# A change to a kernel

A Trainium2 kernel in raw Bass. Each change is traced through the code before it is run; then its result is given, and at the end why.

## The inputs

The reference program's inputs, by name, type and shape:

~~~text
x: float32 [2, 256, 512]
ctx_4096: float32 [2, 512, 512]
L0_attn_Wq: float32 [512, 4096]
L0_attn_bq: float32 [4096]
L0_attn_Wk: float32 [512, 4096]
L0_attn_bk: float32 [4096]
L0_attn_Wv: float32 [512, 4096]
L0_attn_bv: float32 [4096]
L0_attn_Wo: float32 [4096, 512]
L0_attn_bo: float32 [512]
L0_attn_gq: float32 [4096]
L0_attn_gk: float32 [4096]
L0_xattn_x1_scale: float32 [1]
L0_xattn_x1_zp: float32 [1]
L0_xattn_x2_scale: float32 [1]
L0_xattn_x2_zp: float32 [1]
L0_ffn_base_W: float32 [512, 512]
L0_ffn_base_b: float32 [512]
L0_ffn_router_W: float32 [15, 512]
L0_ffn_router_b: float32 [15]
L0_ffn_A: float32 [8, 16, 512]
L0_ffn_B: float32 [8, 512, 16]
L0_ffn_expert_map: int32 [15]
~~~

## The kernel

This version passes the check below. Parts that the changes do not touch are left out, as marked.

~~~python
from contextlib import ExitStack
import concourse.bass as bass
from concourse import mybir
F32 = mybir.dt.float32
F32R = mybir.dt.float32r
BF16 = mybir.dt.bfloat16
I32 = mybir.dt.int32
ALU = mybir.AluOpType
ACT = mybir.ActivationFunctionType
AX = mybir.AxisListType
P = 128
B, S, D = 2, 256, 512
T = B * S
NT = T // P
NC = D // P
SKV = 512
NH, DH = 32, 128
NP = NH // 2
NS = 2 * NH
PW = 2 * DH
INNER = NH * DH
NE, RK, NR = 8, 16, 15
RA = P + NR + 1
EPS_LN, EPS_RMS = 1e-5, 1e-6
ROUND = 12582912.0
WARM_UP = 10
MID = 128.0
QMIN, QMAX = 0.0, 255.0
U1 = 2 * NH
def decoder_layer(nc, x, ctx_t, wk, wq, wv, wo, bk, bq, bv, bo, gk, gq, qscal, ra_w, base_b, router_b, bm_w,
                  expert_map, out):
    st = ExitStack()
    with st:
        def sem(name):
            return st.enter_context(nc.semaphore(name))
        def bank(name, shape, dt=F32):
            return st.enter_context(nc.psum_tensor(name, shape, dt))
        base = (nc.sbuf_base + 63) // 64 * 64
        top = [base]
        def place(name, shape, dt, at=None):
            size = {F32: 4, F32R: 4, BF16: 2, I32: 4}[dt]
            for n in shape[1:]:
                size *= n
            if at is None:
                at = top[0]
                top[0] += (size + 31) // 32 * 32
            return nc.alloc_sbuf_tensor_at(name, shape, dt, offset=at), at
        def here(name, shape, dt, at=None):
            return place(name, shape, dt, at)[0]
        xnt_hi = here("xnt_hi", [P, NC, T], F32R)
        xnt_lo = here("xnt_lo", [P, NC, T], F32R)
        k_all, k_at = place("k_all", [P, NH, T], F32)
        q_all, q_at = place("q_all", [P, NH, T], F32)
        v_hi, vh_at = place("v_hi", [P, 2, NT, PW], F32R)
        v_lo, vl_at = place("v_lo", [P, 2, NT, PW], F32R)
        k_hi = here("k_hi", [P, T], F32R)
        k_lo = here("k_lo", [P, T], F32R)
        q_hi, qh_at = place("q_hi", [P, T], F32R)
        q_lo, ql_at = place("q_lo", [P, T], F32R)
        pt_hi, pt_at = place("pt_hi", [P, 2, S], F32R)
        pt_lo = here("pt_lo", [P, 2, S], F32R)
        o_hi = here("o_hi", [P, T], F32R)
        o_lo = here("o_lo", [P, T], F32R)
        wo_hi = here("wo_hi", [P, D], F32R)
        wo_lo = here("wo_lo", [P, D], F32R)
        raw, raw_at = place("raw", [P, 4, 512], F32)
        probs = here("probs", [P, 2, 2, S], F32, raw_at + 2 * 2048)
        w_hi = here("w_hi", [P, 2, NC * PW], F32R)
        w_lo = here("w_lo", [P, 2, NC * PW], F32R)
        ident = here("ident", [P, P], F32)
        ident_r = here("ident_r", [P, P], F32R)
        ident_b = here("ident_b", [P, P], BF16)
        ones = here("ones", [P, P], F32)
        bk_c = here("bk_c", [P, NH], F32)
        bq_c = here("bq_c", [P, NH], F32)
        bv_c = here("bv_c", [P, NH], F32)
        g_c = here("g_c", [P, NH], F32)
        gq_c = here("gq_c", [P, NH], F32)
        mhalf = here("mhalf", [P, NT], F32)
        ssq = here("ssq", [P, NT], F32)
        rk_t = here("rk_t", [P, NT], F32)
        rq_t = here("rq_t", [P, NT], F32)
        nmax = here("nmax", [P, 2, 2], F32)
        nbias = here("nbias", [P, 2, 2], F32)
        rsum = here("rsum", [P, 2, 2], F32)
        rinv = here("rinv", [P, 2, 2], F32)
        stats = here("stats", [P, NT, 6], F32)
        mv = here("mv", [P, NT, 2], F32)
        vare = here("vare", [P, NT], F32)
        rstd = here("rstd", [P, NT], F32)
        qs_b = here("qs_b", [P, 4], F32)
        qc = here("qc", [P, 8], F32)
        assert top[0] <= nc.sbuf_usable_end, (top[0], nc.sbuf_usable_end)
        half = NT * PW * 4
        acc_k = here("acc_k", [P, T], F32, vh_at + half)
        acc_q = here("acc_q", [P, T], F32, vh_at + half + 2048)
        rkb = here("rkb", [P, T], F32, vl_at + half)
        diag = here("diag", [P, NT, P], F32, vl_at + half + 2048)
        square = here("square", [P, 2, T], F32, pt_at)
        xin = here("xin", [P, NT, D], F32, q_at + (NH - NT) * T * 4)
        KS = T * 4
        ctx_f = here("ctx_f", [P, B * NC, SKV], F32, q_at)
        ctx_k = here("ctx_k", [P, B * NC, SKV], BF16, q_at + 8 * KS)
        xb = here("xb", [P, NT, D], F32, q_at + 12 * KS)
        xb_lo = here("xb_lo", [P, NT, D], F32R, q_at + 12 * KS)
        xb_hi = here("xb_hi", [P, NT, D], F32R, q_at + 16 * KS)
        bo_b = here("bo_b", [P, D], F32, q_at + 20 * KS)
        ctx_kept = nc.dram_tensor("ctx_kept", (P, B * NC, SKV), BF16, kind="Internal").ap()
        x_res = here("x_res", [P, NT, D], F32, k_at)
        rb_b = here("rb_b", [P, NR], F32, k_at + 12 * KS)
        em_i = here("em_i", [P, NR], I32, k_at + 12 * KS + 64)
        bb_b = here("bb_b", [P, D], F32, k_at + 14 * KS)
        bm_f = here("bm_f", [P, D], F32, k_at + 15 * KS)
        ra_f = here("ra_f", [P, NC * RA], F32, k_at + 16 * KS)
        ctx_q = here("ctx_q", [P, B * NC, SKV], BF16, k_at + 18 * KS)
        xn = here("xn", [P, NT, D], F32, q_at)
        q1 = here("q1", [P, NT, D], BF16, q_at + 4 * KS)
        q1t = here("q1t", [P, NT, NC, P], BF16, q_at + 6 * KS)
        corr = here("corr", [P, B, SKV], F32, q_at + 8 * KS)
        hw = here("hw", [P, NT, P], F32, q_at + 10 * KS)
        ones_b = here("ones_b", [P, P], BF16, q_at + 11 * KS)
        small_at = q_at + 12 * KS
        emf = here("emf", [P, NR], F32, small_at)
        onehot = here("onehot", [P, NE, NR], F32, small_at + 128)
        logit = here("logit", [P, NT, NR], F32, small_at + 1024)
        pr = here("pr", [P, NT, NR], F32, small_at + 1536)
        top8 = here("top8", [P, NT, 8], F32, small_at + 2048)
        cut = here("cut", [P, NT, NR], F32, small_at + 2304)
        kept = here("kept", [P, NT, NR], F32, small_at + 2560)
        spread = here("spread", [P, NT, NE, NR], F32, small_at + 3072)
        gate = here("gate", [P, NT, NE], F32, small_at + 5120)
        fsm = here("fsm", [P, 3 * NT], F32, small_at + 5376)
        cs = here("cs", [P, NT], F32, small_at + 5888)
        cm = here("cm", [P, NT], F32, small_at + 5952)
# ... lines 135 to 146 left out
        hwt_lo = here("hwt_lo", [P, NT, P], F32R, ql_at)
        acc = [bank(f"acc{t}", [P, D]) for t in range(NT)]
        p_v = bank("p_v", [P, 2, PW])
        p_s = bank("p_s", [P, 2, S])
# ... lines 151 to 207 left out
        chain = sem("chain")
# ... lines 209 to 236 left out
        low_rank_ready = sem("low_rank_ready")
        max_taken = sem("max_taken")
        router_exp_done = sem("router_exp_done")
        experts_marked = sem("experts_marked")
# ... lines 241 to 246 left out
        def last_halves():
            return [p_flat[NT - 1][:, 0:PW], acc[1][:, 0:PW]]
        def out_parts():
            whole = [(t, slice(0, D), p_flat[t]) for t in range(NT - 1)]
            return whole + [(NT - 1, slice(g * PW, (g + 1) * PW), half) for g, half in enumerate(last_halves())]
        def peeled(n, first, end):
            return isinstance(n, int) and first <= n < end
        def head(a, h):
            return a[:, bass.ds(h, 1), :].rearrange("p a t -> p (a t)")
        def column(a, h):
            return a[:, bass.ds(h, 1)]
        def parts(n):
            return [w[:, n, 0:NC * DH].rearrange("p (c n) -> p c n", c=NC) for w in (w_hi, w_lo)]
        def pair_parts(n):
            return [w[:, n, :].rearrange("p (c n) -> p c n", c=NC) for w in (w_hi, w_lo)]
        block = st.enter_context(nc.Block())
        @block.sync
        def _(sp):
# ... lines 265 to 270 left out
            def load_heads(w, i, before):
                for r in range(4):
                    sp.wait_ge(w_lo_dve, before + 4 * i + r - 3)
                    sp.dma_start(raw[:, r, :], w[bass.ds(4 * i + r, 1)].rearrange("a p n -> (a p) n")
                                 ).then_inc(w_landed[r], 16)
# ... lines 276 to 289 left out
            def load_wv(pair, c, n):
                sp.dma_start(raw[:, n, :], wv[bass.ds(2 * pair + c, 1)].rearrange("a p n -> (a p) n")
                             ).then_inc(w_landed[n], 16)
            def load_wo(h):
                sp.dma_start(raw[:, 1, :], wo[bass.ds(h, 1)].rearrange("a p n -> (a p) n")
                             ).then_inc(w_landed[1], 16)
# ... lines 296 to 298 left out
            def pair_loads(p):
                for j in range(3 if peeled(p, NP - 1, NP) else 4):
                    if peeled(p, 0, 1) and j < 2:
                        sp.wait_ge(w_lo_dve, U1 + 3 + j)
                    else:
                        sp.wait_ge(w_lo_pool, 4 * p + j - 1)
                    if j % 2:
                        load_wo(2 * p + j // 2)
                    else:
                        load_wv(p + 2, j // 2, 0)
# ... lines 309 to 317 left out
            sp.dma_start(bb_b[:], base_b.partition_broadcast(P)).then_inc(base_b_landed, 16)
            sp.dma_start(rb_b[:], router_b.partition_broadcast(P)).then_inc(router_b_landed, 16)
            sp.dma_start(em_i[:], expert_map.partition_broadcast(P)).then_inc(map_landed, 16)
            pair_loads(11)
# ... lines 322 to 332 left out
        def column_sums(pe, b):
            if b == 0:
                pe.wait_ge(ctx_back, 16)
                pe.wait_ge(ones_b_made, 1)
            for c in range(NC):
                mm = pe.matmul(p_flat[1 + b], ones_b[:], ctx_q[:, b * NC + c, :], start=(c == 0), stop=(c == NC - 1))
            mm.then_inc(col_sums_ready, 1)
        def add_column_part(pe, t):
            pe.wait_ge(linear_done, t + 1)
            pe.matmul(acc[t][:], ident[:], corr[:, t // 2, :], start=False, stop=True, skip_group_check=True)
        def transpose_q1(pe, t):
            pe.wait_ge(q1_done, t + 1)
            if t >= 2:
                pe.wait_ge(scaled_done, t - 1)
            for c in range(NC):
                mm = pe.transpose(p_flat[2 + t % 2].bitcast(BF16)[:, c * P:(c + 1) * P],
                                  q1[:, t, c * P:(c + 1) * P], ident_b[:])
            mm.then_inc(q1t_ready, 1)
        def quant_product(pe, t):
            pe.wait_ge(q1t_out, t + 1)
            for c in range(NC):
                pe.matmul(p_flat[t % 2], q1t[:, t, c, :], ctx_q[:, t // 2 * NC + c, :], start=(c == 0),
                          stop=(c == NC - 1))
            for c in range(NC):
                mm = pe.matmul(p_flat[2 + t % 2][:, 511:512], q1t[:, t, c, :], ones_b[:, 0:1],
                               start=(c == 0), stop=(c == NC - 1))
            mm.then_inc(product_ready, 1)
        def transpose_x3(pe, t):
            pe.wait_ge(x3_normed, t + 1)
            for c in range(NC):
                mm = pe.transpose(acc[t][:, c * P:(c + 1) * P], xn[:, t, c * P:(c + 1) * P], ident[:])
            mm.then_inc(x3t_ready, 1)
        def low_rank(pe, t):
# ... lines 366 to 370 left out
            tt = slice(t * P, (t + 1) * P)
            dst = acc[t][:, 0:RA]
            for c in range(NC):
                pe.matmul(dst, xnt_hi[:, c, tt], hi[:, c, :], start=(c == 0), stop=False)
# ... lines 375 to 393 left out
        def _(pe):
# ... lines 395 to 397 left out
            for t in range(NT):
                pe.wait_ge(ln_done, t + 1)
                for c in range(NC):
                    mm = pe.transpose(acc[t][:, c * P:(c + 1) * P], xin[:, t, c * P:(c + 1) * P], ident[:])
                mm.then_inc(xt_ready, 1)
            def project(i, r, before):
# ... lines 404 to 421 left out
            def sum_squares(sums, dst, n):
                pe.wait_ge(summed, n)
                for t in range(NT):
                    mm = pe.matmul(dst[:, t:t + 1], sums[:, t * P:(t + 1) * P], ones[:, 0:1],
                                   start=True, stop=True)
                mm.then_inc(ssq_ready, 1)
# ... lines 428 to 433 left out
            for r in range(4):
                pe.wait_ge(xb_lo_done, r + 1)
                for part in (xb_hi, xb_lo):
                    mm = pe.matmul(acc[r][:], ident_r[:], part[:, r, :], start=(part is xb_hi), stop=False,
                                   skip_group_check=True)
                mm.then_inc(xb_added, 1)
# ... lines 440 to 464 left out
            def transpose_probs(s, b):
                pe.wait_ge(p_normed, s + 1)
                for m in range(2):
                    for a in range(2):
                        mm = pe.transpose(p_t[:, m, a * P:(a + 1) * P],
                                          probs[:, b, a, m * P:(m + 1) * P], ident[:])
                mm.then_inc(pt_ready, 1)
# ... lines 472 to 486 left out
            def project_out(h, b, last):
# ... lines 488 to 495 left out
                for t in (2 * b, 2 * b + 1):
                    tt = slice(t * P, (t + 1) * P)
                    pe.matmul(acc[t][:], oh[:, tt], wh[:], start=False, stop=False, skip_group_check=True)
                    pe.matmul(acc[t][:], ol[:, tt], wh[:], start=False, stop=False, skip_group_check=True)
                    mm = pe.matmul(acc[t][:], oh[:, tt], wl[:], start=False, stop=last,
                                   skip_group_check=True)
                    if last:
# ... lines 503 to 579 left out
            for t in range(NT):
                mm = pe.transpose(acc[0][:, t * P:(t + 1) * P], hw[:, t, :], ident[:])
            mm.then_inc(hwt_ready, 1)
            base_out(pe, 3)
# ... lines 584 to 591 left out
        def _(act):
            def weights_hi(i, r, before, landed):
                u = before + 4 * i + r
                act.wait_ge(w_landed[r], 16 * (landed + i + 1))
                if not peeled(u, 0, 2):
                    act.wait_ge(proj_ready, u - 1)
                act.copy(w_hi[:, r % 2, 0:NC * DH], raw[:, r, :]).then_inc(w_hi_done, 1)
# ... lines 599 to 615 left out
            for t in range(NT):
                act.wait_ge(xt_ready, t + 1)
                act.copy(xnt_hi[:, :, t * P:(t + 1) * P], acc[t][:].rearrange("p (c n) -> p c n", c=NC)
                         ).then_inc(xt_hi, 1)
            weights_hi(0, 1, 0, 0)
# ... lines 621 to 641 left out
            def pair_weights_hi(n, buf, half_, landed):
                act.wait_ge(w_landed[n], 16 * (NH // 2 + landed))
                act.copy(w_hi[:, buf, half_ * 512:(half_ + 1) * 512], raw[:, n, :]).then_inc(w_hi_done, 1)
            def split_k_hi(h):
                act.copy(k_hi[:], head(k_all, h)).then_inc(kq_hi, 1)
            def split_q_hi(h):
                act.copy(q_hi[:], head(q_all, h)).then_inc(kq_hi, 1)
            def v_half_hi(pair, e, par):
                act.wait_ge(v_ready, 2 * pair + e + 1)
                act.copy(v_hi[:, par, 2 * e:2 * e + 2, :], p_v[:]).then_inc(v_hi_done, 1)
            def exps(h, b):
                s = 2 * h + b
                act.wait_ge(nb_done, s + 1)
                for a in range(2):
                    act.activation(probs[:, b, a, :], p_s[:, a, :], ACT.Exp, bias=nbias[:, b, a:a + 1],
                                   scale=rq_t[:, 2 * b + a:2 * b + a + 1], accum_out=rsum[:, b, a:a + 1]
                                   ).then_inc(exp_done, 1)
# ... lines 659 to 672 left out
            def column_part(b):
                act.wait_ge(col_sums_ready, b + 1)
                act.activation(corr[:, b, :], p_flat[1 + b], ACT.Identity, scale=qc[:, 3:4], bias=qc[:, 6:7]
                               ).then_inc(col_part_done, 1)
            def last_out_hi(b):
                act.wait_ge(pv_done, NS - 1 + b)
                cols = slice(b * S, (b + 1) * S)
                act.activation(o_last_hi[:, cols], (p_o[:] if b == 0 else p_flat[0])[:, cols], ACT.Identity,
                               bias=bv_c[:, NH - 1:NH]).then_inc(o_hi_done, 1)
# ... lines 682 to 731 left out
            def linear(t):
                act.wait_ge(coef_ready, t // 2 + 1)
                act.activation(xn[:, t, :], acc[t][:], ACT.Identity, scale=cs[:, t:t + 1], bias=cb[:, t:t + 1]
                               ).then_inc(linear_done, 1)
            def q1_out(t):
                act.wait_ge(q1t_ready, t + 1)
                act.copy(q1t[:, t, :, :].rearrange("p c n -> p (c n)"), p_flat[2 + t % 2].bitcast(BF16)[:, 0:D]
                         ).then_inc(q1t_out, 1)
            def scaled(t):
                act.wait_ge(product_ready, t + 1)
                act.activation(rsd[:, t:t + 1], p_flat[2 + t % 2][:, 511:512], ACT.Copy, scale=qc[:, 5:6]
                               ).then_inc(row_part_done, 1)
                act.wait_ge(row_part_done, t + 1)
                act.activation(xn[:, t, :], p_flat[t % 2], ACT.Identity, scale=qc[:, 2:3], bias=rsd[:, t:t + 1]
                               ).then_inc(scaled_done, 1)
            def normalise(t):
                act.wait_ge(coef_ready, 3 + t)
                act.activation(xn[:, t, :], x_res[:, t, :], ACT.Identity, scale=rstd[:, t:t + 1],
                               bias=cb[:, t:t + 1]).then_inc(x3_normed, 1)
            def x3_hi(t):
                act.wait_ge(x3t_ready, t + 1)
                act.copy(xnt_hi[:, :, t * P:(t + 1) * P], acc[t][:].rearrange("p (c n) -> p c n", c=NC)
                         ).then_inc(x3_hi_done, 1)
            for t in (0, 1):
                linear(t)
            for t in (0, 1):
                q1_out(t)
            for t in (2, 3):
                linear(t)
            for t in (0, 1):
                scaled(t)
            for t in (2, 3):
                q1_out(t)
            normalise(0)
            scaled(2)
            x3_hi(0)
            normalise(1)
            scaled(3)
            x3_hi(1)
            normalise(2)
            normalise(3)
            x3_hi(2)
            x3_hi(3)
            act.wait_ge(max_taken, 1)
            act.activation(pr[:], logit[:], ACT.Exp).then_inc(router_exp_done, 1)
            act.wait_ge(hwt_ready, 1)
            act.copy(hwt_hi[:].rearrange("p t n -> p (t n)"), acc[0][:]).then_inc(hwt_hi_done, 1)
        @block.gpsimd
        def _(pool):
            made = sem("made")
            pool.memset(ident[:], 0.0).then_inc(made, 1)
            pool.memset(mhalf[:], -0.5).then_inc(made, 1)
            pool.memset(ones[:], 1.0).then_inc(made, 1)
            pool.memset(acc_k[:], 0.0).then_inc(made, 1)
            pool.memset(acc_q[:], 0.0).then_inc(made, 1)
            pool.wait_ge(made, 5)
            pool.affine_select(out=ident[:], in_=ident[:], compare_op=ALU.not_equal, fill=1.0, base=0,
                               pattern=[[-1, P]], channel_multiplier=1).then_inc(consts_made, 1)
            for t in range(NT):
                pool.wait_ge(ln_var, t + 1)
                pool.tensor_tensor(rstd[:, t:t + 1], vare[:, t:t + 1], mhalf[:, t:t + 1], ALU.pow
                                   ).then_inc(ln_rstd, 1)
            pool.wait_ge(consts_made, 1)
            pool.tensor_copy(ident_b[:], ident[:]).then_inc(consts_made, 1)
            def add_square(i, r, before, sums):
                u = before + 4 * i + r
                pool.wait_ge(squared, u + 1)
                if not peeled(u, 0, 1):
                    pool.wait_ge(summed, u)
                pool.tensor_tensor(sums[:], sums[:], square[:, r % 2, :], ALU.add).then_inc(summed, 1)
            for r in range(4):
                add_square(0, r, 0, acc_k)
            with pool.Fori(1, NH // 4) as i:
                for r in range(4):
                    add_square(i, r, 0, acc_k)
            pool.wait_ge(ssq_out, 1)
            pool.tensor_tensor(rk_t[:], ssq[:], mhalf[:], ALU.pow).then_inc(rms_done, 1)
            for r in range(4):
                add_square(0, r, NH, acc_q)
            with pool.Fori(1, NH // 4) as i:
                for r in range(4):
                    add_square(i, r, NH, acc_q)
            def chunk_lo(dst, hi, slot, n):
                pool.wait_ge(w_hi_done, U1 + n + 1)
                pool.tensor_tensor(dst, raw[:, slot, :], hi, ALU.subtract).then_inc(w_lo_pool, 1)
            def pair_chunk_lo(buf, half_, slot, n):
                cols = slice(half_ * 512, (half_ + 1) * 512)
                chunk_lo(w_lo[:, buf, cols], w_hi[:, buf, cols], slot, n)
            def split_kq_lo(h):
                pool.wait_ge(kq_hi, 2 * h + 1)
                pool.tensor_tensor(k_lo[:], head(k_all, h), k_hi[:], ALU.subtract).then_inc(kq_lo, 1)
                pool.wait_ge(kq_hi, 2 * h + 2)
                pool.tensor_tensor(q_lo[:], head(q_all, h), q_hi[:], ALU.subtract).then_inc(kq_lo, 1)
            pool.wait_ge(ssq_out, 2)
            pool.tensor_tensor(rq_t[:], ssq[:], mhalf[:], ALU.pow).then_inc(rms_done, 1)
            def mark_experts():
                pool.wait_ge(map_landed, 16)
                pool.tensor_copy(emf[:], em_i[:]).then_inc(made, 1)
                pool.wait_ge(made, 6)
                for e in range(NE):
                    ins = pool.tensor_scalar(onehot[:, e, :], emf[:], float(e), None, ALU.is_equal)
                ins.then_inc(experts_marked, 1)
            def split_low_rank():
                pool.wait_ge(rab_hi_done, 1)
                pool.tensor_tensor(ra_lo[:], ra_f[:], ra_hi[:], ALU.subtract).then_inc(rab_lo_done, 1)
                pool.wait_ge(rab_hi_done, 2)
                pool.tensor_tensor(bm_lo[:], bm_f[:], bm_hi[:], ALU.subtract).then_inc(rab_lo_done, 1)
            def pair(p, par, last=False):
                for j in range(4):
                    h = 2 * p + j // 2
                    if j % 2 == 0 and not (last and j == 2):
                        split_kq_lo(h + 1)
                    if last and j == 3:
                        split_low_rank()
                        break
                    if last and j == 2:
                        pool.wait_ge(wo_last_hi_done, 1)
                        pool.tensor_tensor(wo_last_lo[:], wo_last_f[:], wo_last_hi[:], ALU.subtract
                                           ).then_inc(wo_last_done, 1)
                    if j % 2:
                        chunk_lo(wo_lo[:], wo_hi[:], 1, 4 + 4 * p + j)
                    else:
                        pair_chunk_lo(par, j // 2, 0, 4 + 4 * p + j)
                    if peeled(p, NP - 5, NP - 4) and j == 0:
                        pool.memset(ones_b[:], 1.0).then_inc(ones_b_made, 1)
            pair(0, 0)
            with pool.Fori(0, (NP - 6) // 2) as i:
                pair(2 * i + 1, 1)
                pair(2 * i + 2, 0)
            for p in range(NP - 5, NP - 1):
                pair(p, p % 2)
            pair(NP - 1, 1, last=True)
            for g in range(2):
                pool.wait_ge(var_ready, g + 1)
                pool.tensor_tensor(rstd[:, 2 * g:2 * g + 2], vare[:, 2 * g:2 * g + 2], mhalf[:, 0:2], ALU.pow
                                   ).then_inc(rstd_ready, 1)
            mark_experts()
            for t in range(NT):
                pool.wait_ge(var_ready, 3 + t)
                pool.tensor_tensor(rstd[:, t:t + 1], vare[:, t:t + 1], mhalf[:, 0:1], ALU.pow).then_inc(rstd_ready, 1)
            pool.wait_ge(base_b_landed, 16)
            pool.wait_ge(x3_normed, NT)
            for t in range(NT):
                pool.tensor_tensor(x_res[:, t, :], x_res[:, t, :], bb_b[:], ALU.add).then_inc(base_b_added, 1)
        @block.vector
        def _(dve):
            links = 0
            def link(ins):
                nonlocal links
                links += 1
                ins.then_inc(chain, 1)
                dve.wait_ge(chain, links)
            def later(ins):
                nonlocal links
                links += 1
                ins.then_inc(chain, 1)
                return links
            def done(n):
                dve.wait_ge(chain, n)
            def x_stats(t):
                dve.wait_ge(x_landed[t], 16)
                return later(dve.bn_stats(stats[:, t, :], xin[:, t, :]))
            def aggregate(t, n):
                done(n)
                return later(dve.bn_aggr(mv[:, t, :], stats[:, t, :]))
            def x_variance(t, n):
                done(n)
                dve.tensor_scalar(vare[:, t:t + 1], mv[:, t, 1:2], EPS_LN, None, ALU.add).then_inc(ln_var, 1)
            def normalise_x(t):
                dve.wait_ge(ln_rstd, t + 1)
                dve.tensor_scalar(xin[:, t, :], xin[:, t, :], mv[:, t, 0:1], rstd[:, t:t + 1],
                                  ALU.subtract, ALU.mult).then_inc(ln_done, 1)
            st0 = x_stats(0)
            st1 = x_stats(1)
            ag0 = aggregate(0, st0)
            st2 = x_stats(2)
            x_variance(0, ag0)
            ag1 = aggregate(1, st1)
            st3 = x_stats(3)
            x_variance(1, ag1)
            ag2 = aggregate(2, st2)
            normalise_x(0)
            x_variance(2, ag2)
            ag3 = aggregate(3, st3)
            normalise_x(1)
            x_variance(3, ag3)
            normalise_x(2)
            normalise_x(3)
            def weights_lo(i, r, before):
                dve.wait_ge(w_hi_done, before + 4 * i + r + 1)
                n = r % 2
                dve.tensor_tensor(w_lo[:, n, 0:NC * DH], raw[:, r, :], w_hi[:, n, 0:NC * DH], ALU.subtract
                                  ).then_inc(w_lo_dve, 1)
            def norm_k(i, r):
                h = 4 * i + r
                dve.scalar_tensor_tensor(out=head(k_all, h), in0=head(k_all, h), scalar=column(g_c, h),
                                         in1=rkb[:], op0=ALU.mult, op1=ALU.mult).then_inc(k_normed, 1)
            weights_lo(0, 0, 0)
            for t in range(NT):
                dve.wait_ge(xt_hi, t + 1)
                tt = slice(t * P, (t + 1) * P)
                dve.tensor_tensor(xnt_lo[:, :, tt], acc[t][:].rearrange("p (c n) -> p c n", c=NC),
                                  xnt_hi[:, :, tt], ALU.subtract).then_inc(xt_lo, 1)
            for r in range(1, 4):
                weights_lo(0, r, 0)
            dve.wait_ge(const_landed, 16 * 5)
            link(dve.scalar_tensor_tensor(out=g_c[:], in0=g_c[:], scalar=float(DH) ** -0.5, in1=gq_c[:],
                                          op0=ALU.mult, op1=ALU.mult))
            def quant_constants():
                dve.wait_ge(qs_landed, 16)
                dve.reciprocal(qc[:, 0:1], qs_b[:, 0:1])
                dve.reciprocal(qc[:, 1:2], qs_b[:, 2:3])
                dve.tensor_tensor(qc[:, 2:3], qs_b[:, 0:1], qs_b[:, 2:3], ALU.mult)
                dve.tensor_scalar(qc[:, 3:4], qs_b[:, 1:2], -1.0, MID, ALU.mult, ALU.add)
                link(dve.tensor_scalar(qc[:, 4:5], qs_b[:, 3:4], -1.0, MID, ALU.mult, ALU.add))
                link(dve.tensor_tensor(qc[:, 3:4], qc[:, 3:4], qc[:, 2:3], ALU.mult))
                dve.tensor_tensor(qc[:, 5:6], qc[:, 4:5], qc[:, 2:3], ALU.mult)
                link(dve.scalar_tensor_tensor(out=qc[:, 6:7], in0=qc[:, 4:5], scalar=float(D), in1=qc[:, 3:4],
                                              op0=ALU.mult, op1=ALU.mult))
            def quantise_ctx(g, step):
                n = slice(2 * g, 2 * g + 2)
                c = ctx_f[:, n, :]
                if step == 0:
                    dve.wait_ge(ctx_landed[g], 16)
                    dve.tensor_scalar(c, c, qc[:, 1:2], qs_b[:, 3:4], ALU.mult, ALU.add).then_inc(ctx_step, 1)
                elif step == 1:
                    dve.wait_ge(ctx_step, 2 * g + 1)
                    dve.tensor_scalar(c, c, QMIN, QMAX, ALU.max, ALU.min).then_inc(ctx_step, 1)
                else:
                    dve.wait_ge(ctx_step, 2 * g + 2)
                    dve.tensor_scalar(ctx_k[:, n, :], c, ROUND, ROUND + MID, ALU.add, ALU.subtract
                                      ).then_inc(ctx_quantised, 1)
            def split_x(t, step):
                if step == 0:
                    dve.wait_ge(x_bo_landed, 16 * (NT + 1))
                    dve.tensor_tensor(xb[:, t, :], xb[:, t, :], bo_b[:], ALU.add).then_inc(xb_step, 1)
                elif step == 1:
                    dve.wait_ge(xb_step, 2 * t + 1)
                    dve.tensor_copy(xb_hi[:, t, :], xb[:, t, :]).then_inc(xb_step, 1)
                else:
                    dve.wait_ge(xb_step, 2 * t + 2)
                    dve.tensor_tensor(xb_lo[:, t, :], xb[:, t, :], xb_hi[:, t, :], ALU.subtract
                                      ).then_inc(xb_lo_done, 1)
            for i in range(1, NH // 4):
# ... lines 976 to 985 left out
            def mean_squares(src, n):
                dve.wait_ge(ssq_ready, n)
                dve.tensor_scalar(ssq[:], src[:, 0:NT], 1.0 / INNER, EPS_RMS, ALU.mult, ALU.add
                                  ).then_inc(ssq_out, 1)
            for r in range(3):
# ... lines 991 to 994 left out
            for t in range(NT):
                dve.tensor_scalar(diag[:, t, :], ident[:], rk_t[:, t:t + 1], None, ALU.mult).then_inc(diag_made, 1)
            weights_lo(1, 0, NH)
            dve.wait_ge(rkb_ready, 1)
            link(dve.tensor_copy(rkb[:], p_flat[1]))
            normed = 0
            for u in range(5, NH):
# ... lines 1002 to 1006 left out
            def slot_max(h, b):
                s = 2 * h + b
                dve.wait_ge(scores_ready, s + 1)
                dve.tensor_reduce(nmax[:, b, :], p_s[:], AX.X, ALU.max, negate=True).then_inc(max_done, 1)
                dve.wait_ge(max_done, s + 1)
                dve.tensor_tensor(nbias[:, b, :], nmax[:, b, :], rq_t[:, 2 * b:2 * b + 2], ALU.mult
                                  ).then_inc(nb_done, 1)
            def slot_norm(h, b):
                s = 2 * h + b
                dve.wait_ge(exp_done, 2 * s + 2)
                dve.reciprocal(rinv[:, b, :], rsum[:, b, :]).then_inc(rinv_done, 1)
                dve.wait_ge(rinv_done, s + 1)
                dve.tensor_scalar(probs[:, b, 0, :], probs[:, b, 0, :], rinv[:, b, 0:1], None, ALU.mult)
                dve.tensor_scalar(probs[:, b, 1, :], probs[:, b, 1, :], rinv[:, b, 1:2], None, ALU.mult
                                  ).then_inc(p_normed, 1)
            def v_half_lo(pair, e, par):
                dve.wait_ge(v_hi_done, 2 * pair + e + 1)
                dve.tensor_tensor(v_lo[:, par, 2 * e:2 * e + 2, :], p_v[:], v_hi[:, par, 2 * e:2 * e + 2, :],
                                  ALU.subtract).then_inc(v_lo_done, 1)
            def out_lo(h):
                dve.wait_ge(o_hi_done, h + 1)
                dve.scalar_tensor_tensor(out=o_lo[:], in0=p_o[:], scalar=column(bv_c, h), in1=o_hi[:],
                                         op0=ALU.add, op1=ALU.subtract).then_inc(o_lo_done, 1)
            def first_pairs_lo(n):
                dve.wait_ge(w_hi_done, U1 + n + 1)
                cols = slice(n % 2 * 512, n % 2 * 512 + 512)
                dve.tensor_tensor(w_lo[:, n // 2, cols], raw[:, n % 2, :], w_hi[:, n // 2, cols], ALU.subtract
                                  ).then_inc(w_lo_dve, 1)
            first_pairs_lo(0)
            first_pairs_lo(1)
            dve.wait_ge(kq_hi, 2)
            dve.tensor_tensor(k_lo[:], k_all[:, 0, :], k_hi[:], ALU.subtract).then_inc(kq_lo, 1)
            dve.tensor_tensor(q_lo[:], q_all[:, 0, :], q_hi[:], ALU.subtract).then_inc(kq_lo, 1)
            first_pairs_lo(2)
            v_half_lo(0, 0, 0)
# ... lines 1042 to 1047 left out
            def last_out_lo(b):
                dve.wait_ge(o_hi_done, NH + b)
                cols = slice(b * S, (b + 1) * S)
                dve.scalar_tensor_tensor(out=o_last_lo[:, cols], in0=(p_o[:] if b == 0 else p_flat[0])[:, cols],
                                         scalar=bv_c[:, NH - 1:NH], in1=o_last_hi[:, cols], op0=ALU.add,
                                         op1=ALU.subtract).then_inc(o_lo_done, 1)
            def pair(p, par, last=False):
                for j in range(4):
# ... lines 1056 to 1060 left out
                        out_lo(h - 1)
                    if not end:
                        slot_max(h + b, 1 - b)
                    if end:
                        last_out_lo(0)
                    dve.wait_ge(pt_hi_done, s + 1)
                    dve.tensor_tensor(pt_lo[:], p_t[:], pt_hi[:], ALU.subtract).then_inc(pt_lo_done, 1)
                    if not end:
                        slot_norm(h + b, 1 - b)
                    if b == 1 and not last:
                        v_half_lo(p + 1, j // 2, 1 - par)
            pair(0, 0)
            with dve.Fori(0, (NP - 6) // 2) as i:
                pair(2 * i + 1, 1)
                pair(2 * i + 2, 0)
            for p in range(NP - 5, NP - 1):
                pair(p, p % 2)
            pair(NP - 1, 1, last=True)
            def pair_stats(g):
                for t in (2 * g, 2 * g + 1):
                    dve.wait_ge(x1_ready, t + 1)
                    n = later(dve.bn_stats(stats[:, t, :], acc[t][:]))
                return n
            def pair_variance(g, n):
                t0 = 2 * g
                done(n)
                later(dve.bn_aggr(mv[:, t0, :], stats[:, t0, :]))
                done(later(dve.bn_aggr(mv[:, t0 + 1, :], stats[:, t0 + 1, :])))
                dve.tensor_scalar(vare[:, t0:t0 + 2], mv[:, t0:t0 + 2, 1], EPS_LN, None, ALU.add
                                  ).then_inc(var_ready, 1)
            def pair_coefficients(g):
                a = slice(2 * g, 2 * g + 2)
                dve.wait_ge(rstd_ready, g + 1)
                link(dve.tensor_scalar(cs[:, a], rstd[:, a], qc[:, 0:1], None, ALU.mult))
                link(dve.tensor_tensor(cm[:, a], mv[:, a, 0], cs[:, a], ALU.mult))
                dve.tensor_scalar(cb[:, a], cm[:, a], -1.0, qs_b[:, 1:2], ALU.mult, ALU.add).then_inc(coef_ready, 1)
            def quantise(t0):
                n = [0, 0]
                for k in range(2):
                    t = t0 + k
                    dve.wait_ge(linear_done, t + 1)
                    n[k] = later(dve.tensor_scalar(xn[:, t, :], xn[:, t, :], QMIN, QMAX, ALU.max, ALU.min))
                    if k == 1:
                        done(n[0])
                        dve.tensor_scalar(q1[:, t0, :], xn[:, t0, :], ROUND, ROUND + MID, ALU.add, ALU.subtract
                                          ).then_inc(q1_done, 1)
                done(n[1])
                dve.tensor_scalar(q1[:, t0 + 1, :], xn[:, t0 + 1, :], ROUND, ROUND + MID, ALU.add, ALU.subtract
                                  ).then_inc(q1_done, 1)
            def second_sum(t):
                dve.wait_ge(scaled_done, t + 1)
                dve.tensor_tensor(x_res[:, t, :], acc[t][:], xn[:, t, :], ALU.add).then_inc(x2_done, 1)
            def stats3(t):
                dve.wait_ge(x2_done, t + 1)
                return later(dve.bn_stats(stats[:, t, :], x_res[:, t, :]))
            def variance3(t, n):
                done(n)
                link(dve.bn_aggr(mv[:, t, :], stats[:, t, :]))
                dve.tensor_scalar(vare[:, t:t + 1], mv[:, t, 1:2], EPS_LN, None, ALU.add).then_inc(var_ready, 1)
            def bias3(t):
                dve.wait_ge(rstd_ready, 3 + t)
                dve.scalar_tensor_tensor(out=cb[:, t:t + 1], in0=mv[:, t, 0:1], scalar=-1.0,
                                         in1=rstd[:, t:t + 1], op0=ALU.mult, op1=ALU.mult).then_inc(coef_ready, 1)
            def x3_lo(t):
                dve.wait_ge(x3_hi_done, t + 1)
                tt = slice(t * P, (t + 1) * P)
                dve.tensor_tensor(xnt_lo[:, :, tt], acc[t][:].rearrange("p (c n) -> p c n", c=NC),
                                  xnt_hi[:, :, tt], ALU.subtract).then_inc(x3_lo_done, 1)
            n = pair_stats(0)
            last_out_lo(1)
            pair_variance(0, n)
            pair_coefficients(0)
            n = pair_stats(1)
            pair_variance(1, n)
            quantise(0)
            pair_coefficients(1)
            quantise(2)
            second_sum(0)
            n0 = stats3(0)
            second_sum(1)
            variance3(0, n0)
            n1 = stats3(1)
            bias3(0)
            variance3(1, n1)
            bias3(1)
            second_sum(2)
            x3_lo(0)
            n2 = stats3(2)
            x3_lo(1)
            variance3(2, n2)
            second_sum(3)
            n3 = stats3(3)
            bias3(2)
            variance3(3, n3)
            bias3(3)
            x3_lo(2)
            x3_lo(3)
            dve.wait_ge(router_b_landed, 16)
            for t in range(NT):
                dve.wait_ge(low_rank_ready, t + 1)
                n = later(dve.tensor_tensor(logit[:, t, :], acc[t][:, P:P + NR], rb_b[:], ALU.add))
            done(n)
            def wide(a):
                return a.unsqueeze(2).to_broadcast([P, NT, NR])
            link(dve.tensor_reduce(fsm[:, 0:NT], logit[:], AX.X, ALU.max))
            dve.tensor_tensor(logit[:], logit[:], wide(fsm[:, 0:NT]), ALU.subtract).then_inc(max_taken, 1)
            dve.wait_ge(router_exp_done, 1)
            link(dve.tensor_reduce(fsm[:, NT:2 * NT], pr[:], AX.X, ALU.add))
            link(dve.reciprocal(fsm[:, 2 * NT:3 * NT], fsm[:, NT:2 * NT]))
            link(dve.tensor_tensor(pr[:], pr[:], wide(fsm[:, 2 * NT:3 * NT]), ALU.mult))
            for t in range(NT):
                n = later(dve.max(out=top8[:, t, :], in_=pr[:, t, :]))
            done(n)
            for t in range(NT):
                n = later(dve.match_replace(out=cut[:, t, :], in_to_replace=top8[:, t, :], in_values=pr[:, t, :],
                                            imm_value=-1.0))
            done(n)
            link(dve.scalar_tensor_tensor(out=kept[:], in0=cut[:], scalar=0.0, in1=pr[:],
                                          op0=ALU.is_lt, op1=ALU.mult))
            dve.wait_ge(experts_marked, 1)
            for t in range(NT):
                n = later(dve.tensor_tensor(spread[:, t, :, :], kept[:, t, :].unsqueeze(1).to_broadcast([P, NE, NR]),
                                            onehot[:], ALU.mult))
            done(n)
            link(dve.tensor_reduce(gate[:], spread[:], AX.X, ALU.add))
            for t in range(NT):
                ins = dve.scalar_tensor_tensor(out=hw[:, t, :].rearrange("p (e r) -> p e r", e=NE),
                                               in0=acc[t][:, 0:P].rearrange("p (e r) -> p e r", e=NE), scalar=2.0,
                                               in1=gate[:, t, :].unsqueeze(2).to_broadcast([P, NE, RK]),
                                               op0=ALU.mult, op1=ALU.mult)
            ins.then_inc(hw_done, 1)
            dve.wait_ge(hwt_hi_done, 1)
            dve.tensor_tensor(hwt_lo[:].rearrange("p t n -> p (t n)"), acc[0][:],
                              hwt_hi[:].rearrange("p t n -> p (t n)"), ALU.subtract).then_inc(hwt_lo_done, 1)
            for n, (t, cols, y) in enumerate(out_parts()):
                dve.wait_ge(base_b_added, t + 1)
                dve.wait_ge(y_ready, n + 1)
                dve.tensor_tensor(xn[:, t, cols], y, x_res[:, t, cols], ALU.add
                                  ).then_inc(out_done, 1)
def kernel(**inputs):
    import numpy as np
    from concourse import bacc
    from concourse.bass_utils import run_bass_kernel_spmd
    a = {k: np.asarray(v) for k, v in inputs.items()}
    def per_head(w):
        return np.ascontiguousarray(w.reshape(NC, P, NH, DH).transpose(2, 1, 0, 3)).reshape(NH, P, NC * DH)
    def per_pair(w):
        n = w.shape[1] // PW
        t = w.reshape(2, 2, P, n, PW).transpose(3, 0, 2, 1, 4)
        return np.ascontiguousarray(t).reshape(2 * n, P, 2 * PW)
    def columns(v):
        return np.ascontiguousarray(v.reshape(NH, DH).T)
    wv_base = np.concatenate([a["L0_attn_Wv"], a["L0_ffn_base_W"].T], axis=1)
    a_r = np.concatenate([a["L0_ffn_A"].reshape(NE * RK, D), a["L0_ffn_router_W"],
                          np.zeros((1, D), np.float32)], axis=0)
    arrays = {
        "in_x": a["x"].reshape(NT, P, D),
        "in_ctx": np.ascontiguousarray(a["ctx_4096"].reshape(B * NC, P, SKV).transpose(1, 0, 2)),
        "in_wk": per_head(a["L0_attn_Wk"]),
        "in_wq": per_head(a["L0_attn_Wq"]),
        "in_wv": per_pair(wv_base),
        "in_wo": a["L0_attn_Wo"].reshape(NH, DH, D),
        "in_bk": columns(a["L0_attn_bk"]),
        "in_bq": columns(a["L0_attn_bq"]),
        "in_bv": columns(a["L0_attn_bv"]),
        "in_bo": a["L0_attn_bo"],
        "in_gk": columns(a["L0_attn_gk"]),
        "in_gq": columns(a["L0_attn_gq"]),
        "in_qs": np.concatenate([a["L0_xattn_x1_scale"], a["L0_xattn_x1_zp"], a["L0_xattn_x2_scale"],
                                 a["L0_xattn_x2_zp"]]),
        "in_ra": np.ascontiguousarray(a_r.T.reshape(NC, P, RA).transpose(1, 0, 2)).reshape(P, NC * RA),
        "in_bb": a["L0_ffn_base_b"],
        "in_rb": a["L0_ffn_router_b"],
        "in_bm": np.ascontiguousarray(a["L0_ffn_B"].transpose(0, 2, 1)).reshape(NE * RK, D),
        "in_em": a["L0_ffn_expert_map"],
    }
    nc = bacc.Bacc("TRN2", target_bir_lowering=False, num_devices=1)
    args = [nc.dram_tensor(k, v.shape, mybir.dt.from_np(v.dtype), kind="ExternalInput").ap()
            for k, v in arrays.items()]
    y = nc.dram_tensor("out_y", (NT, P, D), F32, kind="ExternalOutput").ap()
    decoder_layer(nc, *args, y)
    r = run_bass_kernel_spmd(nc, [arrays], core_ids=[0])
    return r.results[0]["out_y"].reshape(B, S, D)
~~~

## The check

Each version is built for the chip and then run in the instruction-level simulator with its race detector on. The run must end, and the outputs must be finite and agree with the reference within bounds. A version can fail by a data race, a semaphore race, a deadlock, NaN or inf, wrong values, a read of memory that it has not written, or a refusal by the build. The simulator fills memory that was never written with NaN and refuses most reads of bytes that still belong to an earlier tile.

## Change 1, to the kernel above

~~~diff
--- before.py
+++ after.py
@@ -27,6 +27,7 @@
 MID = 128.0
 QMIN, QMAX = 0.0, 255.0
 U1 = 2 * NH
+TAKEN = -3.0e38
 def decoder_layer(nc, x, ctx_t, wk, wq, wv, wo, bk, bq, bv, bo, gk, gq, qscal, ra_w, base_b, router_b, bm_w,
                   expert_map, out):
     st = ExitStack()
@@ -829,7 +830,7 @@
                 pool.tensor_copy(emf[:], em_i[:]).then_inc(made, 1)
                 pool.wait_ge(made, 6)
                 for e in range(NE):
-                    ins = pool.tensor_scalar(onehot[:, e, :], emf[:], float(e), None, ALU.is_equal)
+                    ins = pool.tensor_scalar(onehot[:, e, :], emf[:], float(e), 2.0, ALU.is_equal, ALU.mult)
                 ins.then_inc(experts_marked, 1)
             def split_low_rank():
                 pool.wait_ge(rab_hi_done, 1)
@@ -1158,34 +1159,28 @@
             dve.wait_ge(router_b_landed, 16)
             for t in range(NT):
                 dve.wait_ge(low_rank_ready, t + 1)
-                n = later(dve.tensor_tensor(logit[:, t, :], acc[t][:, P:P + NR], rb_b[:], ALU.add))
+                link(dve.tensor_tensor(logit[:, t, :], acc[t][:, P:P + NR], rb_b[:], ALU.add))
+                link(dve.max(out=top8[:, t, :], in_=logit[:, t, :]))
+                n = later(dve.match_replace(out=cut[:, t, :], in_to_replace=top8[:, t, :], in_values=logit[:, t, :],
+                                            imm_value=TAKEN))
             done(n)
-            def wide(a):
-                return a.unsqueeze(2).to_broadcast([P, NT, NR])
-            link(dve.tensor_reduce(fsm[:, 0:NT], logit[:], AX.X, ALU.max))
-            dve.tensor_tensor(logit[:], logit[:], wide(fsm[:, 0:NT]), ALU.subtract).then_inc(max_taken, 1)
+            dve.tensor_tensor(logit[:], logit[:], top8[:, :, 0:1].to_broadcast([P, NT, NR]), ALU.subtract
+                              ).then_inc(max_taken, 1)
             dve.wait_ge(router_exp_done, 1)
-            link(dve.tensor_reduce(fsm[:, NT:2 * NT], pr[:], AX.X, ALU.add))
-            link(dve.reciprocal(fsm[:, 2 * NT:3 * NT], fsm[:, NT:2 * NT]))
-            link(dve.tensor_tensor(pr[:], pr[:], wide(fsm[:, 2 * NT:3 * NT]), ALU.mult))
-            for t in range(NT):
-                n = later(dve.max(out=top8[:, t, :], in_=pr[:, t, :]))
-            done(n)
-            for t in range(NT):
-                n = later(dve.match_replace(out=cut[:, t, :], in_to_replace=top8[:, t, :], in_values=pr[:, t, :],
-                                            imm_value=-1.0))
-            done(n)
-            link(dve.scalar_tensor_tensor(out=kept[:], in0=cut[:], scalar=0.0, in1=pr[:],
+            link(dve.scalar_tensor_tensor(out=kept[:], in0=cut[:], scalar=TAKEN / 2, in1=pr[:],
                                           op0=ALU.is_lt, op1=ALU.mult))
+            total = later(dve.tensor_reduce(fsm[:, NT:2 * NT], pr[:], AX.X, ALU.add))
             dve.wait_ge(experts_marked, 1)
             for t in range(NT):
                 n = later(dve.tensor_tensor(spread[:, t, :, :], kept[:, t, :].unsqueeze(1).to_broadcast([P, NE, NR]),
                                             onehot[:], ALU.mult))
-            done(n)
+            done(total)
+            later(dve.reciprocal(fsm[:, 2 * NT:3 * NT], fsm[:, NT:2 * NT]))
             link(dve.tensor_reduce(gate[:], spread[:], AX.X, ALU.add))
             for t in range(NT):
                 ins = dve.scalar_tensor_tensor(out=hw[:, t, :].rearrange("p (e r) -> p e r", e=NE),
-                                               in0=acc[t][:, 0:P].rearrange("p (e r) -> p e r", e=NE), scalar=2.0,
+                                               in0=acc[t][:, 0:P].rearrange("p (e r) -> p e r", e=NE),
+                                               scalar=fsm[:, 2 * NT + t:2 * NT + t + 1],
                                                in1=gate[:, t, :].unsqueeze(2).to_broadcast([P, NE, RK]),
                                                op0=ALU.mult, op1=ALU.mult)
             ins.then_inc(hw_done, 1)
~~~

### Trace

1. The diff, hunk by hunk.
 - Constants: adds `TAKEN = -3.0e38`.
 - `mark_experts` on the pool: `onehot` becomes `(emf == e) * 2.0`, with the same increments.
 - Router, per-tile loop on the vector engine: after each `logit[:, t, :]` come `dve.max` into `top8`, then `dve.match_replace` into `cut`, now on logits. Semaphore: `chain`.
 - Router, subtraction: `fsm[:, 0:NT]` and the helper `wide` go; `top8[:, :, 0:1]` is broadcast instead. Semaphore: `max_taken`.
 - Router, after the exp: the normalisation of `pr` goes, and `kept` compares `cut` with `TAKEN / 2`. The sum into `fsm[:, NT:2 * NT]` becomes `total = later(...)`.
 - Router, after `spread`: `done(n)` becomes `done(total)`, the reciprocal into `fsm[:, 2 * NT:3 * NT]` moves here with `later`, and `gate` is reduced with `link`.
 - `hw`: scalar 2.0 becomes the column `fsm[:, 2 * NT + t:2 * NT + t + 1]`.

2. `TAKEN`. Is -3.0e38 finite in fp32, and does the test separate? The fp32 limit is about -3.4e38, and `TAKEN / 2` is -1.5e38. Replaced slots give -3.0e38 < -1.5e38, true; an ordinary logit gives false. Nothing adds to `cut`, so no overflow arises.

3. `onehot`. `pool.tensor_scalar(onehot[:, e, :], emf[:], float(e), 2.0, ALU.is_equal, ALU.mult)` has SBUF operands only, so GpSimd's lack of PSUM access is not touched. `emf` is written under `made` 6 and read after `pool.wait_ge(made, 6)`. The increment still sits on the last of eight instructions, as `ins.then_inc(experts_marked, 1)`. Values are 0 or 2.

4. Arithmetic of the gate. Before: normalise `pr`, keep the top 8, sum by expert, multiply by 2. After: keep the top 8 of the raw exponentials, multiply by 2 through `onehot`, sum, multiply by 1/sum in `hw`. Softmax is monotone per row, so the top 8 of 15 logits are the same set. `fsm[:, NT:2 * NT]` is columns 4 to 7 and the reciprocal goes to columns 8 to 11. For t = 0, 2, 3 the `hw` scalar is column 8, 10, 11, inside the 12 columns of `fsm`. The values agree if the order holds.

5. Per-tile loop. Let `links` be N on entry. For t = 0, `link(logit)` is N+1 and waited on, `link(max)` is N+2 and waited on, and `later(match_replace)` is N+3. For t = 2 they are N+7, N+8, N+9. For t = 3 they are N+10, N+11, N+12, and `done(n)` waits for N+12. Can the subtraction overwrite `logit` while a `match_replace` reads it? Every one of the four is counted at or before N+12, so it cannot. `top8` slot 0 is also complete. Is slot 0 the largest value? If it were some other of the top eight, the exponent would only shift by a bounded amount, and the shift cancels in the ratio.

6. Placement. `cut` is at `small_at + 2304` and takes 4 * 15 * 4 = 240 bytes, ending at 2544, below `kept` at 2560. `top8` takes 128 bytes from 2048 and ends at 2176. `pr` ends at 1776. The exp output and the moved `max` share no bytes. `router_b_landed` still precedes the first `logit` write, and `low_rank_ready` still guards each `acc[t]`. The body of `low_rank` is partly left out, but its signal is unchanged.

7. ACT side. `act.wait_ge(max_taken, 1)` then `act.activation(pr[:], logit[:], ACT.Exp)`. The vector engine waits on `router_exp_done` 1 before `kept` and the sum read `pr`. No vector instruction writes `pr` any more, so no write is left to order against it.

8. The tail, with counts. Let `kept` be L; its `link` waits for L. Then:
 - the sum into `fsm[:, 4:8]`: L+1, so `total = L+1`;
 - `spread` for t = 0, 1, 2, 3: L+2, L+3, L+4, L+5, so `n = L+5`;
 - `done(total)`: waits for `chain` >= L+1;
 - `later(dve.reciprocal(...))`: L+6;
 - `link(dve.tensor_reduce(gate[:], spread[:], AX.X, ALU.add))`: L+7, waiting for L+7 only after it has been issued.

9. Is the reciprocal ordered behind its input? It reads columns 4 to 7, written by count L+1, and `done(total)` waits for exactly that. Ordered.

10. Is the `gate` reduction ordered behind `spread`? It reads all of `spread[P, 4, 8, 15]`, written by counts L+2 to L+5. The last wait ahead of it on the vector queue is `done(total)`, met at L+1, before any `spread` write need have finished. The wait inside `link` follows the reduction and cannot protect it. The removed `done(n)` with n = L+5 was the wait that covered these writes. `dve.wait_ge(experts_marked, 1)` stands before the writes and only concerns `onehot`.

11. Does the queue itself close this? The Trainium skill's page "VectorE: DVE Perf Modes" says that the pipeline flush after each op does not make a same-engine read-after-write safe. It also says that a semaphore or one intervening vector op removed the stale read in its measurement. Here the reciprocal stands between `spread[:, 3]` and the reduction, so on silicon the value may well come out right. That measured observation is not a dependency: the reciprocal touches `fsm` only, and nobody waits on its count before the reduction. The kernel itself waits where another op lies between, as with `n0 = stats3(0)`, `second_sum(1)`, then `variance3(0, n0)` with `done(n)`. A detector working from semaphores finds no edge from L+2..L+5 to the reduction.

12. Does `hw` add another fault? It reads `gate` (L+7) and `fsm` columns 8 to 11 (L+6), and `link` waits for L+7, which covers both. Its scalar is a [P, 1] SBUF column, legal as a pointer scalar; `acc[t]` remains the only PSUM tensor input. `ins.then_inc(hw_done, 1)` is unchanged.

13. Can `chain` hang or be met ambiguously? All its increments come from the vector queue, each wait names a count already issued ahead of it, and L+7 is reached after seven more completions. No hang.

14. Weighing. Values, space, operands and semaphore totals hold. The one fault is the read of `spread` by the `gate` reduction with its wait weakened from L+5 to L+1. It is on the only path, unconditionally. The forecast is a data race on `spread` between the vector engine's products and its reduction. The remaining doubt is whether the detector credits the intervening reciprocal.

Verdict before the run: it fails with a data race (chance of passing: 6 in 100).

### Result

The version failed with a data race.

~~~text
RaceCondition: Single-core race (core 0)
READ(spread_124) without proper synchronization with prior op WRITE(spread_124) which is DVE instruction #675, but this READ is only synchronized with DVE instructions through #674.
Prior Instruction I-4541 : DVE TensorTensor wait:S[experts_marked]>=1 out=[dt.float32@spread_124_set:[[480, 128], [1, 120]]] in=[dt.float32@kept_123_set:[[60, 128], [0, 8], [1, 15]], dt.float32@onehot_118_set:[[120, 128], [1, 120]]] op=AluOpType.mult  update:S[chain]++1
Current Instruction I-4547 : DVE TensorReduce out=[dt.float32@gate_125_set:[[32, 128], [1, 32]]] in=[dt.float32@spread_124_set:[[480, 128], [15, 32], [1, 15]]] op=AluOpType.add axis=AxisListType.X  update:S[chain]++1
~~~

## Trying a fix

Step 10 found it: DVE #674 is `total` (L+1), #675 is the first `spread` product (L+2), I-4547 the `gate` reduction. A repair needs a wait for `n` (L+5) before I-4547; placing it after the reciprocal keeps that op's early start.

~~~diff
--- before.py
+++ after.py
@@ -1177,4 +1177,5 @@
             done(total)
             later(dve.reciprocal(fsm[:, 2 * NT:3 * NT], fsm[:, NT:2 * NT]))
+            done(n)
             link(dve.tensor_reduce(gate[:], spread[:], AX.X, ALU.add))
             for t in range(NT):
~~~

The wait for `chain` at L+5 covers all four `spread` writes before the reduction reads them. The reciprocal's L+6 may be in flight at that wait, but it follows the counted increments on the same queue, as `st1` does at `done(n)` for `st0`. No count or placement changes. A later fault in the tail could still show, though `link` at L+7 covers the operands `gate` and `fsm` of `hw`. Chance of passing: 94 in 100.

The patched version passed the check.

The run confirms that a wait for `n` ahead of the `gate` reduction closes the race; the patched version was not run on a chip. This is a cure: it adds one wait that the reduction needs and leaves the reciprocal free to issue once `total` is met. Nothing of the change is given up. No hunk was tested alone.

## Why change 1 failed

The rule that decides the case is that a same-engine read needs a wait or an explicit drain, ahead of it, that covers its last writer; the message reports this read as lacking it. Before the change, `done(n)` stood directly before the reduction and protected it. The Trainium skill's page on VectorE agrees on the rule, but one intervening vector op removed the stale read it measured, so harm on a chip is unclear (not run).

The trace in hindsight. Step 10 decided it, and it holds. The failing run settles the doubt in step 14: the checker gives the intervening reciprocal no credit. The message names only the first product; the same wait also left the other three uncovered. The patched version passes with the other changes in place, so the check found no second fault in them. It keeps the `done(total)` of steps 8 and 9, and the pass agrees that this wait suffices for the reciprocal. Whether the reciprocal would save a chip, as step 11 says may happen, stays open. Nothing decisive rested on left-out lines.

To carry over. When work is moved between a producer and its reader and a `done(...)` is retargeted, list every buffer the old wait covered and check that the new count, or another wait ahead of the reader, still reaches the last writer of each; a `link` around the reader waits too late.
